# A change to a kernel

A Trainium2 kernel in raw Bass. Each change is traced through the code before it is run; then its result is given, and at the end why.

## The inputs

The reference program's inputs, by name, type and shape:

~~~text
x: float32 [64, 256, 256]
ctx_1024: float32 [64, 120, 256]
g_xattn: float32 [2]
g_ffn: float32 [2]
L0_xattn_Wq: float32 [1024, 256]
L0_xattn_Wk: float32 [1024, 256]
L0_xattn_Wv: float32 [1024, 256]
L0_xattn_Wo: float32 [256, 1024]
L0_xattn_bo: float32 [256]
L0_ffn_gate_w: float32 [256, 8]
L0_ffn_gate_b: float32 [8]
L0_ffn_expert_w: float32 [8, 256, 256]
L0_ffn_expert_b: float32 [8, 256]
L1_xattn_wq: float32 [256, 256]
L1_xattn_bq: float32 [256]
L1_xattn_wk: float32 [256, 256]
L1_xattn_bk: float32 [256]
L1_xattn_wv: float32 [256, 256]
L1_xattn_bv: float32 [256]
L1_xattn_wo: float32 [256, 256]
L1_xattn_bo: float32 [256]
L1_ffn_router_indices: int32 [512, 2]
L1_ffn_routing_weights: float32 [512, 8]
L1_ffn_gate_up_proj: float32 [8, 256, 512]
L1_ffn_gate_up_proj_bias: float32 [8, 512]
L1_ffn_down_proj: float32 [8, 256, 256]
L1_ffn_down_proj_bias: float32 [8, 256]
~~~

## The kernel

This version passes the check below. Parts that the changes do not touch are left out, as marked.

~~~python
from contextlib import ExitStack
import concourse.bass as bass
from concourse import mybir
F32 = mybir.dt.float32
F32R = mybir.dt.float32r
I32 = mybir.dt.int32
ALU = mybir.AluOpType
ACT = mybir.ActivationFunctionType
AX_X = mybir.AxisListType.X
P = 128
B, S, D = 64, 256, 256
NK = 120
T = S // P
KD = D // P
H = 16
DH0, DH1 = 64, 16
INNER = H * DH0
NPAIR = H // 2
QUADS = H // 4
HR1 = 32 // DH1
HPM = P // DH1
ROWS4 = 4
NE = 8
NTOK = 512
TT = NTOK // P
EPS = 1e-5
THRESHOLD = 0.1
SWIGLU_ALPHA, LIMIT = 1.702, 7.0
SCALE0, SCALE1 = DH0 ** -0.5, DH1 ** -0.5
ORDER = (
    ("x_st", 0), ("n_load", 0), ("z_hi", 1), ("n_stat", 0), ("y_ffn", 0), ("y_k", 0), ("y_ffn", 1), ("y_v", 0),
    ("z_out", 0), ("x_pv", 0), ("x_mul", 0), ("y_ffn", 2), ("x_pv", 1), ("n_norm", 0), ("y_ffn", 3), ("x_st", 1),
    ("x_pv", 2), ("x_mul", 1), ("x_hi", 0), ("x_mul", 2), ("x_hi", 1), ("y_ffn", 4), ("x_pv", 3), ("y_ffn", 5),
    ("x_mul", 3), ("x_hi", 2), ("x_pv", 4), ("x_mul", 4), ("x_hi", 3), ("x_hi", 4), ("y_ffn", 6), ("x_pv", 5),
    ("y_ffn", 7), ("y_stat3", 0), ("n_ctx", 0), ("n_tr", 0), ("y_norm3", 0), ("x_mul", 5), ("n_k", 0), ("x_pv", 6),
    ("y_tr3", 0), ("p_load", 0), ("x_hi", 5), ("n_k", 1), ("x_pv", 7), ("x_mul", 6), ("x_hi", 6), ("x_mul", 7),
    ("y_q", 0), ("x_hi", 7), ("n_v", 0), ("y_res", 0), ("x_out", 0), ("y_max", 0), ("x_out", 1), ("x_out", 2),
    ("y_max", 1), ("x_out", 3), ("n_res", 0), ("p_stat", 0), ("y_maxt", 0), ("n_q", 0), ("n_q", 1), ("y_maxt", 1),
    ("p_norm", 0), ("n_q", 2), ("n_max", 0), ("n_q", 3), ("p_tr2", 0), ("y_st", 0), ("n_max", 1), ("n_max", 2),
    ("p_gate", 0), ("n_max", 3), ("n_maxt", 0), ("p_lg", 0), ("y_st", 1), ("n_maxt", 1), ("y_pv", 0), ("p_wt", 0),
    ("y_mul", 0), ("y_pv", 1), ("n_v", 1), ("p_eb", 0), ("y_mul", 1), ("y_hi", 0), ("p_ctx", 0),
)
AHEAD = {"n": 1, "x": 0, "p": 0, "y": -1, "z": -2}
FILLS = ("n_ctx", "n_tr", "n_k", "n_v", "n_q", "n_max", "n_maxt", "p_tr2", "p_gate", "p_lg", "p_ctx", "p_wt", "p_eb",
         "x_pv", "z_out", "y_pv", "y_k", "y_v", "y_ffn", "y_tr3", "y_q", "y_max", "y_maxt")
NG = 4
def ring_jobs():
    jobs = []
    for name, k in ORDER:
        if name in FILLS:
            each = {"n_max": 2, "y_max": ROWS4}.get(name, 1)
            jobs += [(name, each * k + o) for o in range(each)]
    return jobs
JOBS = ring_jobs()
BANK = {job: at % NG for at, job in enumerate(JOBS)}
def fills(bank, j):
    return [job for job in JOBS if BANK[job] == bank and 0 <= j + AHEAD[job[0][0]] < B]
BEFORE = [{j: sum(len(fills(bank, u)) for u in range(-1, j)) for j in range(-1, B + 2)} for bank in range(NG)]
X_K, X_V, X_Q, X_MAX, X_MAXT = ([(name, c) for c in range(n)] for name, n in (
    ("n_k", 2), ("n_v", 2), ("n_q", 4), ("n_max", 8), ("n_maxt", 2)))
X_CTX, X_TR, Y_TR2, Y_GATE, Y_LG, Y_CTX, Y_WT, Y_EB, Y_K, Y_V, Y_TR3, Y_Q = ((name, 0) for name in (
    "n_ctx", "n_tr", "p_tr2", "p_gate", "p_lg", "p_ctx", "p_wt", "p_eb", "y_k", "y_v", "y_tr3", "y_q"))
X_PV, Y_PV, Y_OUT = [("x_pv", p) for p in range(NPAIR)], [("y_pv", m) for m in range(KD)], ("z_out", 0)
Y_FFN, Y_MAX, Y_MAXT = ([(name, j) for j in range(n)] for name, n in (("y_ffn", 8), ("y_max", 8), ("y_maxt", 2)))
def steps(x, y, n, p, z):
    batch = {"x": x, "y": y, "n": n, "p": p, "z": z}
    return [(name, k, batch[name[0]]) for name, k in ORDER if batch[name[0]] is not None]
class Signal:
    def __init__(self, sem, per):
        self.sem, self.per = sem, per
    def wait(self, eng, i, k):
        value = i * self.per + k
        if isinstance(value, int) and value <= 0:
            return
        eng.wait_ge(self.sem, value)
class Ring:
    def __init__(self, banks, filled, emptied):
        self.banks, self.filled, self.emptied = banks, filled, emptied
    def bank(self, job):
        return self.banks[BANK[job]]
    def count(self, i, job):
        bank, ahead = BANK[job], AHEAD[job[0][0]]
        j = i - ahead if isinstance(i, int) else 2
        mine = fills(bank, j)
        value = BEFORE[bank][j] + mine.index(job) + 1
        return value if isinstance(i, int) else i * len(mine) + (value - (2 + ahead) * len(mine))
    def reached(self, eng, sems, job, value):
        if not isinstance(value, int) or value > 0:
            eng.wait_ge(sems[BANK[job]], value)
    def to_fill(self, eng, i, job, *used):
        jobs = job if isinstance(job, list) else [job]
        for job in jobs:
            self.reached(eng, self.emptied, job, self.count(i, job) - 1)
        self.all_empty(eng, i, [u for u in used if BANK[u] not in [BANK[job] for job in jobs]])
    def full(self, eng, i, job):
        self.reached(eng, self.filled, job, self.count(i, job))
    def empty(self, eng, i, job):
        self.reached(eng, self.emptied, job, self.count(i, job))
    def all_empty(self, eng, i, jobs):
        for bank in range(NG):
            last = [job for job in jobs if BANK[job] == bank]
            if last:
                self.empty(eng, i, max(last, key=lambda job: (-AHEAD[job[0][0]], JOBS.index(job))))
    def has_filled(self, ins, job):
        ins.then_inc(self.filled[BANK[job]], 1)
    def has_emptied(self, ins, job):
        ins.then_inc(self.emptied[BANK[job]], 1)
def flamingo_stack(nc, x, ctx, gates, wq, wk, wv, wo, bo, gate_b, ew, eb, w1, w1k, w1v, bqkv1, bo1,
                   router_idx, router_w, gu, gu_b, dn, dn_b, out):
    es = ExitStack()
    with es:
        def sb(name, shape, dt=F32):
            return es.enter_context(nc.sbuf_tensor(name, shape, dt))
        def pb(name):
            return es.enter_context(nc.psum_tensor(name, [P, 512], F32))
        def sem(name):
            return es.enter_context(nc.semaphore(name))
        def signal(name, per=1):
            return Signal(sem(name), per)
        def pair(name, shape):
            return sb(name + "_hi", shape, F32R), sb(name + "_lo", shape, F32R)
# ... lines 122 to 126 left out
        w1k_s, w1v_s = sb("w1k_s", [P, KD, D]), sb("w1v_s", [P, KD, D])
        eb3 = sb("eb3", [P, D], F32R)
        stage = (wk_s, wv_s)
        def w1q_s(n):
            return w1_s[n][:, 0:KD * D].rearrange("p (k n) -> p k n", k=KD)
        def w1o_s(n):
            return w1_s[n][:, KD * D:2 * KD * D].rearrange("p (k n) -> p k n", k=KD)
# ... lines 134 to 140 left out
        bqkv1_s = sb("bqkv1_s", [P, 3, KD])
        neg_half, eps = sb("neg_half", [P, TT]), sb("eps", [P, T])
        x_in = sb("x_in", [P, T, D])
        x_res = sb("x_res", [P, T, D])
        x_st6, x_mv, x_rstd = sb("x_st6", [P, T, 6]), sb("x_mv", [P, T, 2]), sb("x_rstd", [P, 2, T])
        xT = pair("xT", [P, KD, S])
        q = pair("q", [P, NPAIR, S])
        kT = pair("kT", [P, NPAIR, NK])
        kmx, half = sb("kmx", [P, NPAIR, 2, NK], F32R), sb("half", [P, 2])
        vx = sb("vx", [P, H, P])
        x_nm, x_nmT = sb("x_nm", [P, T, P]), sb("x_nmT", [P, S], F32R)
        xn = sb("xn", [P, T, D])
        ctx_in, ctxT = sb("ctx_in", [NK, D]), sb("ctxT", [P, KD, NK])
        prob = sb("prob", [NK, 2, 2, 2, S])
        an, inv = sb("an", [P, 3, S]), sb("inv", [64, 2, 2 * S])
        x1 = sb("x1", [P, T, D])
        y_st6, y_mv, y_rstd = sb("y_st6", [P, T, 6]), sb("y_mv", [P, T, 2]), sb("y_rstd", [P, 2, T])
        yT = pair("yT", [P, KD, S])
        lg_w, lg_n, lgT = sb("lg_w", [P, T, P]), sb("lg_n", [P, 4, T]), sb("lgT", [P, S])
        lg = lg_w[:, :, 0:NE]
        wT = sb("wT", [P, S], F32R)
        q1 = pair("q1", [P, KD, S])
        k1 = pair("k1", [P, KD, NK])
# ... lines 164 to 172 left out
        scores = es.enter_context(nc.psum_tensor("scores", [P, ROWS4, 512], F32))
        pv = [scores[:, 2, :], scores[:, 3, :]]
        stage_in = [sem("stage_in0"), sem("stage_in1")]
        small_in = sem("small_in")
        last_in = sem("last_in")
        split_hi, split_lo = sem("split_hi"), sem("split_lo")
        gate_zeroed = sem("gate_zeroed")
        tanh_done, const_done, setup_done = sem("tanh_done"), sem("const_done"), sem("setup_done")
        ring = Ring(g_banks, [sem(f"filled{n}") for n in range(NG)], [sem(f"emptied{n}") for n in range(NG)])
        x_loaded, ctx_loaded, ctx1_loaded = (signal("x_loaded", 16), signal("ctx_loaded", 16),
                                             signal("ctx1_loaded", 16))
        x_stats, x_rs, x_resd, x_normed = (signal("x_stats", 2), signal("x_rs", 2), signal("x_resd"),
                                           signal("x_normed"))
        x_hi = signal("x_hi", 7)
        x_kmx = signal("x_kmx", 2)
        x_scored, x_probs = signal("x_scored", QUADS), signal("x_probs", QUADS)
        x_logged = signal("x_logged", NPAIR)
        x_recip = signal("x_recip", NPAIR)
        x_out_in, x_made = signal("x_out_in"), signal("x_made")
        x_attn_hi, x_attn_lo = signal("x_attn_hi", NPAIR), signal("x_attn_lo", NPAIR)
        y_stats, y_rs, y_resd, y_normed = (signal("y_stats", 4), signal("y_rs", 4), signal("y_resd"),
                                           signal("y_normed", 2))
        y_hi, y_kmask = signal("y_hi", 4), signal("y_kmask", 1)
# ... lines 196 to 206 left out
        out_rows = out.rearrange("b (t p) d -> b p t d", p=P)
        def flat(a):
            return a.rearrange("p k n -> p (k n)")
        wv_f, wk_f = flat(wv_s[:]), flat(wk_s[:])
# ... lines 211 to 219 left out
        M_COEF = 1 + 3 * TT
# ... lines 221 to 224 left out
        block = es.enter_context(nc.Block())
        def run(eng, table):
            def one(*batches):
                for name, k, i in steps(*batches):
                    if name in table:
                        table[name](i, k)
            one(None, None, 0, None, None)
            one(0, None, 1, 0, None)
            one(1, 0, 2, 1, None)
            one(2, 1, 3, 2, 0)
            with eng.Fori(3, B - 1) as i:
                one(i, i - 1, i + 1, i, i - 2)
            one(B - 1, B - 2, None, B - 1, B - 3)
            one(None, B - 1, None, None, B - 2)
            one(None, None, None, None, B - 1)
# ... lines 240 to 242 left out
        NSPLIT = len(splits)
        def staged(n):
            return flat(stage[n % 2][:])[:, 0:splits[n][0].shape[1]]
        EB_ROWS = (0, 32, 64)
        SMALL = 16 * 11
        ZEROED, CONST = 10, 13
        SET_UP = 6
        @block.sync
        def _(sp):
            for n in range(NSPLIT):
                if n >= 2:
                    sp.wait_ge(split_lo, n - 1)
                sp.dma_start(staged(n), splits[n][0]).then_inc(stage_in[n % 2], 16)
                if n == 0:
                    for dst, src in ((tg, gates), (bo_tg, bo), (bo1_tg, bo1)):
                        sp.dma_start(dst[:], src.partition_broadcast(P)).then_inc(small_in, 16)
                    for dst, src in ((gate_b_s, gate_b), (bqkv1_s[:], bqkv1), (rw_s, router_w), (idx_s, router_idx), (gu_b_s, gu_b)):
                        sp.dma_start(dst[:], src).then_inc(small_in, 16)
                    sp.wait_ge(const_done, ZEROED)
                    for r in EB_ROWS:
                        sp.dma_start(eb_s[r:r + NE, :], eb).then_inc(small_in, 16)
            sp.dma_start(w1k_s[:], w1k).then_inc(last_in, 16)
            sp.dma_start(w1v_s[:], w1v).then_inc(last_in, 16)
            sp.wait_ge(split_lo, NSPLIT)
            sp.dma_start(wk_s[:], wk).then_inc(last_in, 16)
            sp.dma_start(wv_s[:], wv).then_inc(last_in, 16)
            def y_out(i, _):
                ring.empty(sp, i, Y_OUT)
                sp.dma_start(out_rows[i], y_x3[:]).then_inc(y_stored.sem, 16)
            run(sp, {"z_out": y_out})
            sp.wait_ge(y_stored.sem, 16 * B)
            for b in range(NTOK // S):
                sp.dma_start(xm[:, b * T:(b + 1) * T, :], out_rows[b]).then_inc(m_in, 16)
            sp.wait_ge(m_zeroed, 1)
            sp.dma_start(eb_s[0:NE, :], dn_b).then_inc(m_in, 16)
            for e in range(NE):
                if e >= 2:
                    sp.wait_ge(m_up, KD * (e - 1))
                sp.dma_start(gu_s[e % 2], gu[e]).then_inc(m_gu_in[e % 2], 16)
                if e >= 2:
                    sp.wait_ge(m_down, e)
                sp.dma_start(dn_s[e % 2][:], dn[e]).then_inc(m_dn_in[e % 2], 16)
            sp.wait_ge(m_acc, 1 + NE)
            for b in range(NTOK // S):
                sp.dma_start(out_rows[b], xm[:, b * T:(b + 1) * T, :]).then_inc(m_stored, 16)
            sp.wait_ge(m_stored, 16 * (NTOK // S))
        @block.gpsimd
        def _(pool):
# ... lines 291 to 293 left out
            g.iota(expert_no[:], pattern=[[1, NE]], base=0, channel_multiplier=0,
                   allow_small_or_imprecise_dtypes=True).then_inc(const_done, 1)
            g.memset(vx[:], 1.0).then_inc(const_done, 1)
            pool.wait_ge(const_done, ZEROED)
            g.affine_select(out=ident[:], in_=ident[:], compare_op=ALU.not_equal, fill=1.0, base=0,
# ... lines 299 to 304 left out
            def rstd(mv, rs, stats, k_stats, done, k, i):
                stats.wait(pool, i, k_stats)
                g.tensor_tensor(rs[:, 0, :], mv[:, :, 1], eps[:], ALU.add).then_inc(done.sem, 1)
                done.wait(pool, i, k + 1)
                g.tensor_tensor(rs[:, 1, :], rs[:, 0, :], neg_half[:, 0:T], ALU.pow).then_inc(done.sem, 1)
            def n_norm(i, _):
                rstd(x_mv, x_rstd, x_stats, 2, x_rs, 0, i)
            def n_res(i, _):
                x_loaded.wait(pool, i, 16)
                x_made.wait(pool, i, 0)
                g.tensor_tensor(x_res[:], x_in[:], bo_tg[:].unsqueeze(1).broadcast_to([P, T, D]),
                                ALU.add).then_inc(x_resd.sem, 1)
            def y_norm2(i, _):
                rstd(y_mv, y_rstd, y_stats, 2, y_rs, 0, i)
            def y_stat3(i, _):
                rstd(y_mv, y_rstd, y_stats, 4, y_rs, 2, i)
            def y_res(i, _):
                y_stored.wait(pool, i, 0)
                g.tensor_tensor(y_x3[:], x1[:], bo1_tg[:].unsqueeze(1).broadcast_to([P, T, D]),
                                ALU.add).then_inc(y_resd.sem, 1)
            def y_k(i, _):
                ring.empty(pool, i, Y_K)
                for part in range(2):
                    last = g.tensor_tensor(
                        kbd1[part][:], k1[part][:].bitcast(F32).unsqueeze(2).broadcast_to([P, KD, HR1, NK]),
                        own_row[:].unsqueeze(1).unsqueeze(3).broadcast_to([P, KD, HR1, NK]), ALU.mult)
                last.then_inc(y_kmask.sem, 1)
            def x_k(i, c):
                x_hi.wait(pool, i, 2 + c)
                g.tensor_tensor(kmx[:, 4 * c:4 * c + 4, :, :],
                                kT[0][:, 4 * c:4 * c + 4, :].bitcast(F32).unsqueeze(2).broadcast_to([P, 4, 2, NK]),
                                half[:].unsqueeze(1).unsqueeze(3).broadcast_to([P, 4, 2, NK]),
                                ALU.mult).then_inc(x_kmx.sem, 1)
            def x_lo(i, p):
                x_attn_hi.wait(pool, i, p + 1)
                g.tensor_tensor(q[1][:, p, :], an[:, p % 3, :], q[0][:, p, :].bitcast(F32),
                                ALU.subtract).then_inc(x_attn_lo.sem, 1)
# ... lines 342 to 352 left out
        def _(act):
            a = nc.scalar
            for n in range(NSPLIT):
                act.wait_ge(stage_in[n % 2], 16 * (n // 2 + 1))
                a.copy(splits[n][1], staged(n)).then_inc(split_hi, 1)
            act.wait_ge(small_in, SMALL)
            a.activation(tg[:], tg[:], ACT.Tanh).then_inc(tanh_done, 1)
# ... lines 360 to 371 left out
            a.copy(ident_r[0:64, :], ident[0:64, 0:NPAIR])
            a.copy(ident_r[64:128, :], ident[64:128, 64:64 + NPAIR]).then_inc(setup_done, 1)
            def hi_of(done, i, job, cols, dst):
                ring.full(act, i, job)
                a.copy(dst, ring.bank(job)[:, 0:cols]).then_inc(done.sem, 1)
            def x_tr(i, _):
                hi_of(x_hi, i, X_TR, KD * S, flat(xT[0][:]))
            def x_ctx(i, _):
                ring.full(act, i, X_CTX)
                ring.has_emptied(a.copy(flat(ctxT[:]), ring.bank(X_CTX)[:, 0:KD * NK]), X_CTX)
            def y_ctx(i, _):
                ring.full(act, i, Y_CTX)
                ring.has_emptied(a.copy(flat(ctxT[:]), ring.bank(Y_CTX)[:, 0:KD * NK]), Y_CTX)
            def n_load(i, _):
                x_resd.wait(act, i, 0)
                act.dma_start(x_in[:], x_rows[i]).then_inc(x_loaded.sem, 16)
                act.dma_start(ctx_in[:], ctx[i]).then_inc(ctx_loaded.sem, 16)
            def p_load(i, _):
                act.dma_start(ctx_in[:], ctx[i]).then_inc(ctx1_loaded.sem, 16)
            def x_k(i, c):
                hi_of(x_hi, i, X_K[c], 4 * NK, flat(kT[0][:, 4 * c:4 * c + 4, :]))
            def x_v(i, c):
                ring.full(act, i, X_V[c])
                ring.has_emptied(a.copy(vx[0:NK, 8 * c:8 * c + 8, 0:DH0],
                                      ring.bank(X_V[c])[0:NK, :].rearrange("p (h d) -> p h d", d=DH0)), X_V[c])
            def x_q(i, c):
                hi_of(x_hi, i, X_Q[c], 2 * S, flat(q[0][:, 2 * c:2 * c + 2, :]))
            def y_tr(job):
                return lambda i, _: hi_of(y_hi, i, job, KD * S, flat(yT[0][:]))
            def biased_hi(i, job, cols, dst, b):
                ring.full(act, i, job)
                for m in range(KD):
                    last = a.activation(dst[:, m, :], ring.bank(job)[:, m * cols:(m + 1) * cols], ACT.Identity,
                                        bias=bqkv1_s[:, b, m:m + 1])
                last.then_inc(y_hi.sem, 1)
            def y_k(i, _):
                y_kmask.wait(act, i, 0)
                biased_hi(i, Y_K, NK, k1[0], 1)
            def y_q(i, _):
                biased_hi(i, Y_Q, S, q1[0], 0)
            def y_v(i, _):
                ring.full(act, i, Y_V)
                ring.has_emptied(a.copy(vx1_rows[0:NK, :, 0:DH1],
                                        ring.bank(Y_V)[0:NK, 0:D].rearrange("p (h d) -> p h d", d=DH1)), Y_V)
            def y_gate(i, _):
                ring.full(act, i, Y_GATE)
                ring.has_emptied(a.activation(lgT[0:NE, :], ring.bank(Y_GATE)[0:NE, 0:S], ACT.Identity, bias=gate_b_s[:]),
                               Y_GATE)
            def y_lg(i, _):
                ring.empty(act, i, Y_LG)
                a.activation(lg, lg, ACT.Exp).then_inc(y_exp.sem, 1)
            def y_wt(i, _):
                ring.full(act, i, Y_WT)
                for r in (EB_ROWS[0], EB_ROWS[2]):
                    last = a.copy(wT[r:r + NE, :], ring.bank(Y_WT)[0:NE, 0:S])
                last.then_inc(y_wt_hi.sem, 1)
            def x_maxt_copy(i, t):
                ring.full(act, i, X_MAXT[t])
                ring.has_emptied(a.copy(x_nmT[:, t * P:(t + 1) * P], ring.bank(X_MAXT[t])[:, 0:P]), X_MAXT[t])
            def y_maxt_copy(i, t):
                ring.full(act, i, Y_MAXT[t])
                ring.has_emptied(a.copy(y_nmT[:, t * P:(t + 1) * P], ring.bank(Y_MAXT[t])[:, 0:P]), Y_MAXT[t])
            def exp(e, banks, scale, done):
                a.activation(prob[:, e % 2].rearrange("p o u s -> p (o u s)"),
                             scores[0:NK, banks, :].rearrange("p o c -> p (o c)"), ACT.Exp, scale=scale).then_inc(done.sem, 1)
            def x_st(i, g):
                for e in (2 * g, 2 * g + 1):
                    x_scored.wait(act, i, e + 1)
                    if e >= 2:
                        ring.full(act, i, X_PV[2 * e - 3])
                    exp(e, slice(e % 2 * 2, e % 2 * 2 + 2), SCALE0, x_probs)
            def y_st(i, m):
                y_scored.wait(act, i, m + 1)
                for e in (2 * m, 2 * m + 1):
                    if e == 2:
                        ring.full(act, i, Y_PV[0])
                    exp(e, slice(e % 2 * 2, e % 2 * 2 + 2), SCALE1, y_probs)
            def invert(sums, dst, logged, inverted, i, k):
                a.activation(dst, sums, ACT.Ln).then_inc(logged.sem, 1)
                logged.wait(act, i, k)
                a.activation(dst, dst, ACT.Exp, scale=-1.0).then_inc(inverted.sem, 1)
            def x_pv(i, p):
                ring.full(act, i, X_PV[p])
                if p >= 2:
                    ring.empty(act, i, X_PV[p - 2])
                invert(ring.bank(X_PV[p])[64:128, :], inv[:, p % 2, :], x_logged, x_recip, i, p + 1)
            def x_attn_split(i, p):
                ring.empty(act, i, X_PV[p])
                a.copy(q[0][:, p, :], an[:, p % 3, :]).then_inc(x_attn_hi.sem, 1)
            def y_attn_split(i, m):
                y_attn.wait(act, i, m + 1)
                a.activation(q1[0][:, m, :], an[:, m, :], ACT.Identity,
                             bias=bqkv1_s[:, 2, m:m + 1]).then_inc(y_attn_hi.sem, 1)
            run(act, {"n_load": n_load, "p_load": p_load, "n_tr": x_tr, "n_ctx": x_ctx, "n_k": x_k, "n_v": x_v,
                      "n_q": x_q, "p_tr2": y_tr(Y_TR2), "p_ctx": y_ctx, "y_k": y_k, "y_v": y_v, "p_gate": y_gate, "p_lg": y_lg,
                      "p_wt": y_wt, "y_tr3": y_tr(Y_TR3), "y_q": y_q, "n_maxt": x_maxt_copy, "y_maxt": y_maxt_copy,
                      "x_st": x_st, "y_st": y_st,
                      "x_pv": x_pv, "x_hi": x_attn_split, "y_hi": y_attn_split, "z_hi": y_attn_split})
            for k in range(KD):
                act.wait_ge(m_tr, k + 1)
                a.copy(xmT[:, k, :], pv[k]).then_inc(m_trc, 1)
            act.wait_ge(m_tr, KD + 1)
            act.wait_ge(m_rs, 3)
            a.copy(m_cT[0:NE, :], xg[0][0:NE, :]).then_inc(m_trc, 1)
            for n in range(KD * NE):
                act.wait_ge(m_gate, n + 1)
# ... lines 478 to 481 left out
        def _(pe):
# ... lines 483 to 487 left out
            def products(out_, terms, first=True, last=True):
                n = 0
                for lhsT, rhs in terms:
                    for u, v in ((0, 0), (1, 0), (0, 1)):
                        n += 1
                        ins = t_.matmul(out_, lhsT[u], rhs[v], start=first and n == 1,
                                        stop=last and n == 3 * len(terms))
                return ins
            def products32(out_, terms):
                for n, (lhsT, rhs) in enumerate(terms):
                    ins = t_.matmul(out_, lhsT, rhs, start=n == 0, stop=n == len(terms) - 1)
                return ins
            def both(parts, *at):
                return parts[0][at], parts[1][at]
            ALL = slice(None)
            def transposes(job, src, normed, k_normed):
                def step(i, _):
                    normed.wait(pe, i, k_normed)
                    ring.to_fill(pe, i, job)
                    for k in range(KD):
                        for t in range(T):
                            ins = t_.transpose(ring.bank(job)[:, k * S + t * P:k * S + (t + 1) * P],
                                               src[:, t, k * P:(k + 1) * P], ident[:])
                    ring.has_filled(ins, job)
                return step
            def ctx_transposes(job, src, loaded):
                def step(i, _):
                    loaded.wait(pe, i, 16)
                    ring.to_fill(pe, i, job)
                    for k in range(KD):
                        ins = t_.transpose(ring.bank(job)[:, k * NK:(k + 1) * NK], src[:, k * P:(k + 1) * P],
                                           ident[0:NK, 0:NK])
                    ring.has_filled(ins, job)
                return step
            def x_k(i, c):
                ring.to_fill(pe, i, X_K[c], X_CTX)
                for m in range(4):
                    col = (4 * c + m) * P
                    ins = products32(ring.bank(X_K[c])[:, m * NK:(m + 1) * NK],
                                     [(wk_s[:, k, col:col + P], ctxT[:, k, :]) for k in range(KD)])
                ring.has_filled(ins, X_K[c])
            def x_v(i, c):
                ring.to_fill(pe, i, X_V[c], X_CTX)
                ins = products32(ring.bank(X_V[c])[0:NK, :],
                                 [(ctxT[:, k, :], wv_s[:, k, 512 * c:512 * (c + 1)]) for k in range(KD)])
                ring.has_filled(ins, X_V[c])
            def x_q(i, c):
                ring.to_fill(pe, i, X_Q[c], X_TR)
                for m in range(2):
                    col = slice((2 * c + m) * P, (2 * c + m + 1) * P)
                    ins = products(ring.bank(X_Q[c])[:, m * S:(m + 1) * S],
                                   [(both(wq_s, ALL, k, col), both(xT, ALL, k, ALL)) for k in range(KD)])
                ring.has_filled(ins, X_Q[c])
            def x_max(i, n):
# ... lines 542 to 544 left out
                for job, pairs in zip(X_MAX[2 * n:2 * n + 2], ((0, 1), (2, 3))):
# ... lines 546 to 548 left out
                    ring.has_filled(ins, job)
            def y_max(i, t):
                jobs = Y_MAX[ROWS4 * t:ROWS4 * (t + 1)]
                y_kmask.wait(pe, i, 1)
# ... lines 553 to 560 left out
            def x_maxt_in_(i, t):
                ring.to_fill(pe, i, X_MAXT[t], *X_MAX[4 * t:4 * t + 4])
                ins = t_.transpose(ring.bank(X_MAXT[t])[:, 0:P], x_nm[:, t, :], ident[:])
                ring.has_filled(ins, X_MAXT[t])
            def y_maxt_in_(i, t):
                ring.to_fill(pe, i, Y_MAXT[t], *Y_MAX[ROWS4 * t:ROWS4 * (t + 1)])
                ins = t_.transpose(ring.bank(Y_MAXT[t])[:, 0:P], y_nm[:, t, :], ident[:])
                ring.has_filled(ins, Y_MAXT[t])
# ... lines 569 to 582 left out
            def x_st(i, g):
                ring.all_empty(pe, i, X_MAXT)
                for e in (2 * g, 2 * g + 1):
                    if g >= 1:
                        x_probs.wait(pe, i, e - 1)
                    scores_of_quad(e, lambda rows, p: both(kT, rows, p, ALL),
                                   lambda rows, p: both(q, rows, p, ALL), x_nmT).then_inc(x_scored.sem, 1)
            def y_st(i, m):
                ring.all_empty(pe, i, Y_MAXT)
                if m == 0:
                    x_made.wait(pe, min(i, B - 2) if isinstance(i, int) else i, 2)
                else:
                    y_probs.wait(pe, i, 2)
# ... lines 596 to 600 left out
                            t_.matmul(scores[0:NK, j, cols], kbd1[a][rows, m, h, :], q1[b][rows, m, :],
                                      start=a + b == 0, stop=False)
                    for j in range(ROWS4):
                        rows, c = slice(32 * j, 32 * j + 32), HR1 * m + h
                        ins = t_.matmul(scores[0:NK, j, cols], ident_y[rows, c:c + 1].broadcast_to([32, NK]),
                                        y_nmT[rows, :], start=False, stop=True)
                ins.then_inc(y_scored.sem, 1)
            def x_pv(i, p):
                x_probs.wait(pe, i, p // 2 + 1)
                ring.to_fill(pe, i, X_PV[p], *(X_V if p == 0 else ()))
                for o in range(2):
                    ins = t_.matmul(ring.bank(X_PV[p])[:, o * S:(o + 1) * S], vx[0:NK, 2 * p + o, :], prob[:, p // 2 % 2, o, p % 2, :],
                                    start=True, stop=True)
                ring.has_filled(ins, X_PV[p])
            def y_pv(i, m):
                y_probs.wait(pe, i, 2 * m + 2)
                ring.to_fill(pe, i, Y_PV[m], Y_V)
                for h in range(HR1):
                    for j in range(ROWS4):
                        ins = t_.matmul(ring.bank(Y_PV[m])[32 * j:32 * j + 32, h * S:(h + 1) * S],
                                        vx1_rows[0:NK, HPM * m + HR1 * j + h, :], prob[:, j // 2, j % 2, h, :],
                                        start=True, stop=True)
                ring.has_filled(ins, Y_PV[m])
            def x_out(i, c):
                t, k0 = c // 2, (c % 2) * 4
                x_attn_lo.wait(pe, i, k0 + 4)
                ins = products(scores[:, 0, t * D:(t + 1) * D],
                               [(both(q, ALL, k, slice(t * P, (t + 1) * P)), both(wo_s, ALL, k, ALL))
                                for k in range(k0, k0 + 4)], first=k0 == 0, last=k0 == 4)
                if c == 3:
                    ins.then_inc(x_out_in.sem, 1)
            def y_k(i, _):
                ring.to_fill(pe, i, Y_K, Y_CTX)
                for m in range(KD):
                    ins = products32(ring.bank(Y_K)[:, m * NK:(m + 1) * NK],
                                     [(w1k_s[:, k, m * P:(m + 1) * P], ctxT[:, k, :]) for k in range(KD)])
                ring.has_filled(ins, Y_K)
            def y_v(i, _):
                ring.to_fill(pe, i, Y_V, Y_CTX)
                ins = products32(ring.bank(Y_V)[0:NK, 0:D], [(ctxT[:, k, :], w1v_s[:, k, :]) for k in range(KD)])
                ring.has_filled(ins, Y_V)
            def y_gate(i, _):
                ring.to_fill(pe, i, Y_GATE, Y_TR2)
                ring.has_filled(products(ring.bank(Y_GATE)[:, 0:S],
                                       [(both(gate_s, ALL, k, ALL), both(yT, ALL, k, ALL))
                                        for k in range(KD)]), Y_GATE)
            def y_lg(i, _):
                ring.to_fill(pe, i, Y_LG, Y_GATE)
                for t in range(T):
                    ins = t_.transpose(ring.bank(Y_LG)[:, t * P:(t + 1) * P], lgT[:, t * P:(t + 1) * P], ident[:])
                ring.has_filled(ins, Y_LG)
            def y_wt(i, _):
                y_gated.wait(pe, i, 9)
                ring.to_fill(pe, i, Y_WT)
                for t in range(T):
                    ins = t_.transpose(ring.bank(Y_WT)[:, t * P:(t + 1) * P], lg_w[:, t, :], ident[:])
                ring.has_filled(ins, Y_WT)
            def y_eb(i, _):
                ring.to_fill(pe, i, Y_EB, Y_WT)
                for t in range(T):
                    ins = t_.matmul(ring.bank(Y_EB)[:, t * D:(t + 1) * D], wT[:, t * P:(t + 1) * P], eb3[:],
                                    start=True, stop=True)
                ring.has_filled(ins, Y_EB)
            def y_ffn(i, j):
                t, n = j % T, j // T
                ring.to_fill(pe, i, Y_FFN[j], Y_TR2)
                ins = products(ring.bank(Y_FFN[j])[:], [(both(yT, ALL, k, slice(t * P, (t + 1) * P)),
                                                        both(ew_s, ALL, k, slice(2 * D * n, 2 * D * (n + 1))))
                                                       for k in range(KD)])
                ring.has_filled(ins, Y_FFN[j])
            def y_q(i, _):
                ring.to_fill(pe, i, Y_Q, Y_TR3)
                for m in range(KD):
                    col = slice(m * P, (m + 1) * P)
                    ins = products(ring.bank(Y_Q)[:, m * S:(m + 1) * S],
                                   [((w1q_s(0)[:, k, col], w1q_s(1)[:, k, col]), both(yT, ALL, k, ALL))
                                    for k in range(KD)])
                ring.has_filled(ins, Y_Q)
            def y_out(i, _):
                y_attn_lo.wait(pe, i, 2)
                ring.to_fill(pe, i, Y_OUT)
                for t in range(T):
                    ins = products(ring.bank(Y_OUT)[:, t * D:(t + 1) * D],
                                   [(both(q1, ALL, k, slice(t * P, (t + 1) * P)),
                                     (w1o_s(0)[:, k, :], w1o_s(1)[:, k, :])) for k in range(KD)])
                ring.has_filled(ins, Y_OUT)
            run(pe, {
                "n_tr": transposes(X_TR, xn, x_normed, 1),
                "n_ctx": ctx_transposes(X_CTX, ctx_in, ctx_loaded),
                "p_ctx": ctx_transposes(Y_CTX, ctx_in, ctx1_loaded),
                "n_k": x_k, "n_v": x_v, "n_q": x_q, "p_tr2": transposes(Y_TR2, xn, y_normed, 1),
                "y_k": y_k, "y_v": y_v, "p_gate": y_gate, "p_lg": y_lg, "n_max": x_max, "p_wt": y_wt, "p_eb": y_eb,
                "y_ffn": y_ffn, "n_maxt": x_maxt_in_, "x_st": x_st, "y_st": y_st,
                "x_pv": x_pv, "y_pv": y_pv, "y_tr3": transposes(Y_TR3, xn, y_normed, 2), "y_q": y_q,
                "y_max": y_max, "y_maxt": y_maxt_in_, "x_out": x_out, "z_out": y_out})
            pe.wait_ge(m_norm, 3)
            for k in range(KD):
                for t in range(TT):
                    ins = t_.transpose(pv[k][:, t * P:(t + 1) * P], xmn[:, t, k * P:(k + 1) * P],
# ... lines 700 to 756 left out
            def statistics(src, st6, mv, stats):
                for t in range(T):
                    ins = v.bn_stats(st6[:, t, :], src[:, t, :])
                ins.then_inc(stats.sem, 1)
                dve.drain()
                for t in range(T):
                    ins = v.bn_aggr(mv[:, t, :], st6[:, t, :])
                ins.then_inc(stats.sem, 1)
            def normalise(src, mv, rs, dst, normed):
                for t in range(T):
                    ins = v.tensor_scalar(dst[:, t, :], src[:, t, :], mv[:, t, 0:1], rs[:, 1, t:t + 1],
                                          ALU.subtract, ALU.mult)
                ins.then_inc(normed.sem, 1)
            def n_stat(i, _):
                x_loaded.wait(dve, i, 16)
                statistics(x_in, x_st6, x_mv, x_stats)
            def n_norm(i, _):
                x_rs.wait(dve, i, 2)
                normalise(x_in, x_mv, x_rstd, xn, x_normed)
            def p_stat(i, _):
                x_made.wait(dve, i, 1)
                statistics(x1, y_st6, y_mv, y_stats)
            def p_norm(i, _):
                y_rs.wait(dve, i, 2)
                normalise(x1, y_mv, y_rstd, xn, y_normed)
            def y_stat3(i, _):
                ring.all_empty(dve, i, Y_FFN[6:8])
                statistics(x1, y_st6, y_mv, y_stats)
            def y_norm3(i, _):
                y_rs.wait(dve, i, 4)
                normalise(x1, y_mv, y_rstd, xn, y_normed)
            def lo_of(done, k, i, job, cols, dst, hi):
                done.wait(dve, i, k)
                ring.has_emptied(v.tensor_tensor(dst, ring.bank(job)[:, 0:cols], hi.bitcast(F32), ALU.subtract), job)
            def x_tr(i, _):
                lo_of(x_hi, 1, i, X_TR, KD * S, flat(xT[1][:]), flat(xT[0][:]))
            def x_k(i, c):
                lo_of(x_hi, 2 + c, i, X_K[c], 4 * NK, flat(kT[1][:, 4 * c:4 * c + 4, :]), flat(kT[0][:, 4 * c:4 * c + 4, :]))
            def normalised(pvo, k, dst):
                for o in range(2):
                    cols = slice(o * S, (o + 1) * S)
                    ins = v.tensor_tensor(dst[64 * o:64 * o + 64, :], pvo[0:64, cols], inv[:, k, cols], ALU.mult)
                return ins
            def x_mul(i, p):
                x_recip.wait(dve, i, p + 1)
                if p >= 3:
                    x_attn_lo.wait(dve, i, p - 2)
                ring.has_emptied(normalised(ring.bank(X_PV[p]), p % 2, an[:, p % 3, :]), X_PV[p])
# ... lines 805 to 814 left out
            def x_q(i, c):
                lo_of(x_hi, 4 + c, i, X_Q[c], 2 * S, flat(q[1][:, 2 * c:2 * c + 2, :]),
                      flat(q[0][:, 2 * c:2 * c + 2, :]))
            def y_tr(job, k):
                return lambda i, _: lo_of(y_hi, k, i, job, KD * S, flat(yT[1][:]), flat(yT[0][:]))
            def biased_lo(i, k, job, cols, parts, b):
                y_hi.wait(dve, i, k)
                for m in range(KD):
                    ins = v.scalar_tensor_tensor(out=parts[1][:, m, :], in0=ring.bank(job)[:, m * cols:(m + 1) * cols],
                                                 scalar=bqkv1_s[:, b, m:m + 1], in1=parts[0][:, m, :].bitcast(F32),
                                                 op0=ALU.add, op1=ALU.subtract)
                ring.has_emptied(ins, job)
            def y_k(i, _):
                y_kmask.wait(dve, i, 0)
                biased_lo(i, 2, Y_K, NK, k1, 1)
            def y_q(i, _):
                biased_lo(i, 4, Y_Q, S, q1, 0)
            def maxima(job, heads):
                ring.full(dve, *job)
                ring.has_emptied(v.tensor_reduce(heads, ring.bank(job[1])[:, 0:4 * NK].rearrange("p (h n) -> p h n", h=4),
                                                 AX_X, ALU.max, negate=True), job[1])
            def x_max(i, n):
                t, c = n // 2, n % 2
                by_pair = x_nm[:, t, :].rearrange("p (o k) -> p k o", o=2)
                for j in range(2):
                    maxima((i, X_MAX[2 * n + j]), by_pair[:, 4 * c + 2 * j:4 * c + 2 * j + 2, :])
            def y_max(i, t):
                for j in range(ROWS4):
                    maxima((i, Y_MAX[ROWS4 * t + j]), y_nm[:, t, 32 * j:32 * j + KD * HR1])
            def over_experts(a):
                return a.unsqueeze(2).broadcast_to([P, T, NE])
            def y_gate(i, _):
                done = y_gated
                ring.full(dve, i, Y_LG)
                logits = ring.bank(Y_LG)[:, 0:T * P].rearrange("p (t e) -> p t e", t=T)[:, :, 0:NE]
                v.tensor_reduce(lg_n[:, 0, :], logits, AX_X, ALU.max, negate=True).then_inc(done.sem, 1)
                done.wait(dve, i, 1)
                ring.has_emptied(v.tensor_tensor(lg, logits, over_experts(lg_n[:, 0, :]), ALU.add), Y_LG)
                ring.empty(dve, i, Y_LG)
                y_exp.wait(dve, i, 1)
                v.tensor_reduce(lg_n[:, 1, :], lg, AX_X, ALU.add).then_inc(done.sem, 1)
                done.wait(dve, i, 2)
                v.reciprocal(lg_n[:, 2, :], lg_n[:, 1, :]).then_inc(done.sem, 1)
                done.wait(dve, i, 3)
                v.tensor_tensor(lg, lg, over_experts(lg_n[:, 2, :]), ALU.mult).then_inc(done.sem, 1)
                done.wait(dve, i, 4)
                v.scalar_tensor_tensor(out=lg, in0=lg, scalar=THRESHOLD, in1=lg,
                                       op0=ALU.is_ge, op1=ALU.mult).then_inc(done.sem, 1)
                done.wait(dve, i, 5)
                v.tensor_reduce(lg_n[:, 1, :], lg, AX_X, ALU.add).then_inc(done.sem, 1)
                done.wait(dve, i, 6)
                v.scalar_tensor_tensor(out=lg_n[:, 3, :], in0=lg_n[:, 1, :], scalar=0.0, in1=lg_n[:, 1, :],
                                       op0=ALU.is_equal, op1=ALU.add).then_inc(done.sem, 1)
                done.wait(dve, i, 7)
                v.reciprocal(lg_n[:, 2, :], lg_n[:, 3, :]).then_inc(done.sem, 1)
                done.wait(dve, i, 8)
                v.scalar_tensor_tensor(out=lg, in0=lg, scalar=tg[:, 2:3], in1=over_experts(lg_n[:, 2, :]),
                                       op0=ALU.mult, op1=ALU.mult).then_inc(done.sem, 1)
            def y_wt(i, _):
                y_wt_hi.wait(dve, i, 1)
                lo_rows = slice(EB_ROWS[1], EB_ROWS[1] + NE)
                ring.has_emptied(v.tensor_tensor(wT[lo_rows, :], ring.bank(Y_WT)[0:NE, 0:S], wT[0:NE, :].bitcast(F32),
                                               ALU.subtract), Y_WT)
            def y_eb(i, _):
                ring.full(dve, i, Y_EB)
                ring.has_emptied(v.tensor_tensor(flat(x1[:]), ring.bank(Y_EB)[:], flat(x1[:]), ALU.add), Y_EB)
# ... lines 881 to 893 left out
            def y_attn_split(i, m):
                y_attn_hi.wait(dve, i, m + 1)
                v.scalar_tensor_tensor(out=q1[1][:, m, :], in0=an[:, m, :], scalar=bqkv1_s[:, 2, m:m + 1],
                                       in1=q1[0][:, m, :].bitcast(F32), op0=ALU.add,
                                       op1=ALU.subtract).then_inc(y_attn_lo.sem, 1)
            def x_out(i, c):
                if c == 3:
                    x_resd.wait(dve, i, 1)
                    y_resd.wait(dve, i, 0)
                    x_out_in.wait(dve, i, 1)
                    v.scalar_tensor_tensor(out=flat(x1[:]), in0=scores[:, 0, :], scalar=tg[:, 0:1], in1=flat(x_res[:]),
                                           op0=ALU.mult, op1=ALU.add).then_inc(x_made.sem, 1)
            def y_out(i, _):
                y_resd.wait(dve, i, 1)
                ring.full(dve, i, Y_OUT)
                ring.has_emptied(v.scalar_tensor_tensor(out=flat(y_x3[:]), in0=ring.bank(Y_OUT)[:], scalar=tg[:, 1:2],
                                                        in1=flat(y_x3[:]), op0=ALU.mult, op1=ALU.add), Y_OUT)
# ... lines 911 to 941 left out
            def add_down(t, scalar):
                dst, src = xm[:, t, :], scores[:, t // 2, (t % 2) * D:(t % 2 + 1) * D]
                if scalar is None:
                    return v.tensor_tensor(dst, src, dst, ALU.add)
                return v.scalar_tensor_tensor(out=dst, in0=src, scalar=scalar, in1=dst, op0=ALU.mult, op1=ALU.add)
# ... lines 947 to 951 left out
            def add_expert(e):
                dve.wait_ge(m_down, e + 2)
                for t in range(TT):
                    ins = add_down(t, coef[:, e, t:t + 1])
                ins.then_inc(m_acc, 1)
                dve.wait_ge(m_acc, e + 2)
# ... lines 958 to 978 left out
def kernel(**inputs):
# ... lines 980 to 985 left out
    def rows(w):
        return _np.ascontiguousarray(w.reshape(-1, P, w.shape[-1]).transpose(1, 0, 2))
    def columns(b):
        return b.reshape(-1, P).T
# ... lines 990 to 1011 left out
    for name in order:
        v = _np.ascontiguousarray(arrays[name])
        maps[f"in_{name}"] = v
        args.append(nc.dram_tensor(f"in_{name}", v.shape, _mybir.dt.from_np(v.dtype), kind="ExternalInput").ap())
    args.append(nc.dram_tensor("out_0", (B, S, D), F32, kind="ExternalOutput").ap())
# ... lines 1017 to 1020 left out
~~~

## The check

Each version is built for the chip and then run in the instruction-level simulator with its race detector on. The run must end, and the outputs must be finite and agree with the reference within bounds. A version can fail by a data race, a semaphore race, a deadlock, NaN or inf, wrong values, a read of memory that it has not written, or a refusal by the build. The simulator fills memory that was never written with NaN and refuses most reads of bytes that still belong to an earlier tile.

## Change 1, to the kernel above

~~~diff
--- before.py
+++ after.py
@@ -32,16 +32,16 @@
     ("z_out", 0), ("x_pv", 0), ("x_mul", 0), ("y_ffn", 2), ("x_pv", 1), ("n_norm", 0), ("y_ffn", 3), ("x_st", 1),
     ("x_pv", 2), ("x_mul", 1), ("x_hi", 0), ("x_mul", 2), ("x_hi", 1), ("y_ffn", 4), ("x_pv", 3), ("y_ffn", 5),
     ("x_mul", 3), ("x_hi", 2), ("x_pv", 4), ("x_mul", 4), ("x_hi", 3), ("x_hi", 4), ("y_ffn", 6), ("x_pv", 5),
-    ("y_ffn", 7), ("y_stat3", 0), ("n_ctx", 0), ("n_tr", 0), ("y_norm3", 0), ("x_mul", 5), ("n_k", 0), ("x_pv", 6),
-    ("y_tr3", 0), ("p_load", 0), ("x_hi", 5), ("n_k", 1), ("x_pv", 7), ("x_mul", 6), ("x_hi", 6), ("x_mul", 7),
-    ("y_q", 0), ("x_hi", 7), ("n_v", 0), ("y_res", 0), ("x_out", 0), ("y_max", 0), ("x_out", 1), ("x_out", 2),
-    ("y_max", 1), ("x_out", 3), ("n_res", 0), ("p_stat", 0), ("y_maxt", 0), ("n_q", 0), ("n_q", 1), ("y_maxt", 1),
-    ("p_norm", 0), ("n_q", 2), ("n_max", 0), ("n_q", 3), ("p_tr2", 0), ("y_st", 0), ("n_max", 1), ("n_max", 2),
-    ("p_gate", 0), ("n_max", 3), ("n_maxt", 0), ("p_lg", 0), ("y_st", 1), ("n_maxt", 1), ("y_pv", 0), ("p_wt", 0),
-    ("y_mul", 0), ("y_pv", 1), ("n_v", 1), ("p_eb", 0), ("y_mul", 1), ("y_hi", 0), ("p_ctx", 0),
+    ("y_ffn", 7), ("y_stat3", 0), ("p_hold", 0), ("n_ctx", 0), ("n_tr", 0), ("y_norm3", 0), ("x_mul", 5), ("n_k", 0),
+    ("x_pv", 6), ("y_tr3", 0), ("x_hi", 5), ("n_k", 1), ("x_pv", 7), ("x_mul", 6), ("x_hi", 6), ("x_mul", 7),
+    ("y_q", 0), ("x_hi", 7), ("n_v", 0), ("n_vx", 0), ("y_res", 0), ("x_out", 0), ("y_max", 0), ("x_out", 1),
+    ("x_out", 2), ("y_max", 1), ("x_out", 3), ("n_res", 0), ("p_stat", 0), ("y_maxt", 0), ("n_q", 0), ("n_q", 1),
+    ("y_maxt", 1), ("p_norm", 0), ("n_q", 2), ("n_max", 0), ("n_q", 3), ("p_tr2", 0), ("y_st", 0), ("n_max", 1),
+    ("n_max", 2), ("p_gate", 0), ("n_max", 3), ("n_maxt", 0), ("p_lg", 0), ("y_st", 1), ("n_maxt", 1), ("y_pv", 0),
+    ("p_wt", 0), ("y_mul", 0), ("y_pv", 1), ("n_v", 1), ("n_vx", 1), ("p_eb", 0), ("y_mul", 1), ("y_hi", 0),
 )
 AHEAD = {"n": 1, "x": 0, "p": 0, "y": -1, "z": -2}
-FILLS = ("n_ctx", "n_tr", "n_k", "n_v", "n_q", "n_max", "n_maxt", "p_tr2", "p_gate", "p_lg", "p_ctx", "p_wt", "p_eb",
+FILLS = ("n_ctx", "n_tr", "n_k", "n_v", "n_q", "n_max", "n_maxt", "p_tr2", "p_gate", "p_lg", "p_wt", "p_eb",
          "x_pv", "z_out", "y_pv", "y_k", "y_v", "y_ffn", "y_tr3", "y_q", "y_max", "y_maxt")
 NG = 4
 def ring_jobs():
@@ -58,8 +58,8 @@
 BEFORE = [{j: sum(len(fills(bank, u)) for u in range(-1, j)) for j in range(-1, B + 2)} for bank in range(NG)]
 X_K, X_V, X_Q, X_MAX, X_MAXT = ([(name, c) for c in range(n)] for name, n in (
     ("n_k", 2), ("n_v", 2), ("n_q", 4), ("n_max", 8), ("n_maxt", 2)))
-X_CTX, X_TR, Y_TR2, Y_GATE, Y_LG, Y_CTX, Y_WT, Y_EB, Y_K, Y_V, Y_TR3, Y_Q = ((name, 0) for name in (
-    "n_ctx", "n_tr", "p_tr2", "p_gate", "p_lg", "p_ctx", "p_wt", "p_eb", "y_k", "y_v", "y_tr3", "y_q"))
+X_CTX, X_TR, Y_TR2, Y_GATE, Y_LG, Y_WT, Y_EB, Y_K, Y_V, Y_TR3, Y_Q = ((name, 0) for name in (
+    "n_ctx", "n_tr", "p_tr2", "p_gate", "p_lg", "p_wt", "p_eb", "y_k", "y_v", "y_tr3", "y_q"))
 X_PV, Y_PV, Y_OUT = [("x_pv", p) for p in range(NPAIR)], [("y_pv", m) for m in range(KD)], ("z_out", 0)
 Y_FFN, Y_MAX, Y_MAXT = ([(name, j) for j in range(n)] for name, n in (("y_ffn", 8), ("y_max", 8), ("y_maxt", 2)))
 def steps(x, y, n, p, z):
@@ -147,10 +147,11 @@
         q = pair("q", [P, NPAIR, S])
         kT = pair("kT", [P, NPAIR, NK])
         kmx, half = sb("kmx", [P, NPAIR, 2, NK], F32R), sb("half", [P, 2])
-        vx = sb("vx", [P, H, P])
+        vx, v_new = sb("vx", [P, H, P]), sb("v_new", [NK, 2, H // 2 * DH0])
         x_nm, x_nmT = sb("x_nm", [P, T, P]), sb("x_nmT", [P, S], F32R)
         xn = sb("xn", [P, T, D])
         ctx_in, ctxT = sb("ctx_in", [NK, D]), sb("ctxT", [P, KD, NK])
+        ctx_y = sb("ctx_y", [P, KD, NK])
         prob = sb("prob", [NK, 2, 2, 2, S])
         an, inv = sb("an", [P, 3, S]), sb("inv", [64, 2, 2 * S])
         x1 = sb("x1", [P, T, D])
@@ -179,8 +180,8 @@
         gate_zeroed = sem("gate_zeroed")
         tanh_done, const_done, setup_done = sem("tanh_done"), sem("const_done"), sem("setup_done")
         ring = Ring(g_banks, [sem(f"filled{n}") for n in range(NG)], [sem(f"emptied{n}") for n in range(NG)])
-        x_loaded, ctx_loaded, ctx1_loaded = (signal("x_loaded", 16), signal("ctx_loaded", 16),
-                                             signal("ctx1_loaded", 16))
+        x_loaded, ctx_loaded = signal("x_loaded", 16), signal("ctx_loaded", 16)
+        ctx_held, v_moved = signal("ctx_held", 16), signal("v_moved", 32)
         x_stats, x_rs, x_resd, x_normed = (signal("x_stats", 2), signal("x_rs", 2), signal("x_resd"),
                                            signal("x_normed"))
         x_hi = signal("x_hi", 7)
@@ -269,7 +270,19 @@
             def y_out(i, _):
                 ring.empty(sp, i, Y_OUT)
                 sp.dma_start(out_rows[i], y_x3[:]).then_inc(y_stored.sem, 16)
-            run(sp, {"z_out": y_out})
+            def hold(i, _):
+                for job in (Y_K, Y_V):
+                    if not isinstance(i, int) or i > 0:
+                        ring.full(sp, i - 1, job)
+                ring.empty(sp, i, X_CTX)
+                sp.dma_start(ctx_y[:], ctxT[:]).then_inc(ctx_held.sem, 16)
+            def x_vx(i, c):
+                if not isinstance(i, int) or i > 0:
+                    ring.full(sp, i - 1, X_PV[4 * c + 3])
+                ring.empty(sp, i, X_V[c])
+                sp.dma_start(vx[0:NK, 8 * c:8 * c + 8, 0:DH0],
+                             v_new[:, c, :].rearrange("p (h d) -> p h d", d=DH0)).then_inc(v_moved.sem, 16)
+            run(sp, {"z_out": y_out, "p_hold": hold, "n_vx": x_vx})
             sp.wait_ge(y_stored.sem, 16 * B)
             for b in range(NTOK // S):
                 sp.dma_start(xm[:, b * T:(b + 1) * T, :], out_rows[b]).then_inc(m_in, 16)
@@ -378,22 +391,18 @@
                 hi_of(x_hi, i, X_TR, KD * S, flat(xT[0][:]))
             def x_ctx(i, _):
                 ring.full(act, i, X_CTX)
+                ctx_held.wait(act, i, 0)
                 ring.has_emptied(a.copy(flat(ctxT[:]), ring.bank(X_CTX)[:, 0:KD * NK]), X_CTX)
-            def y_ctx(i, _):
-                ring.full(act, i, Y_CTX)
-                ring.has_emptied(a.copy(flat(ctxT[:]), ring.bank(Y_CTX)[:, 0:KD * NK]), Y_CTX)
             def n_load(i, _):
                 x_resd.wait(act, i, 0)
                 act.dma_start(x_in[:], x_rows[i]).then_inc(x_loaded.sem, 16)
                 act.dma_start(ctx_in[:], ctx[i]).then_inc(ctx_loaded.sem, 16)
-            def p_load(i, _):
-                act.dma_start(ctx_in[:], ctx[i]).then_inc(ctx1_loaded.sem, 16)
             def x_k(i, c):
                 hi_of(x_hi, i, X_K[c], 4 * NK, flat(kT[0][:, 4 * c:4 * c + 4, :]))
             def x_v(i, c):
+                v_moved.wait(act, i - 1, 16 * (c + 1))
                 ring.full(act, i, X_V[c])
-                ring.has_emptied(a.copy(vx[0:NK, 8 * c:8 * c + 8, 0:DH0],
-                                      ring.bank(X_V[c])[0:NK, :].rearrange("p (h d) -> p h d", d=DH0)), X_V[c])
+                ring.has_emptied(a.copy(v_new[:, c, :], ring.bank(X_V[c])[0:NK, :]), X_V[c])
             def x_q(i, c):
                 hi_of(x_hi, i, X_Q[c], 2 * S, flat(q[0][:, 2 * c:2 * c + 2, :]))
             def y_tr(job):
@@ -462,8 +471,8 @@
                 y_attn.wait(act, i, m + 1)
                 a.activation(q1[0][:, m, :], an[:, m, :], ACT.Identity,
                              bias=bqkv1_s[:, 2, m:m + 1]).then_inc(y_attn_hi.sem, 1)
-            run(act, {"n_load": n_load, "p_load": p_load, "n_tr": x_tr, "n_ctx": x_ctx, "n_k": x_k, "n_v": x_v,
-                      "n_q": x_q, "p_tr2": y_tr(Y_TR2), "p_ctx": y_ctx, "y_k": y_k, "y_v": y_v, "p_gate": y_gate, "p_lg": y_lg,
+            run(act, {"n_load": n_load, "n_tr": x_tr, "n_ctx": x_ctx, "n_k": x_k, "n_v": x_v,
+                      "n_q": x_q, "p_tr2": y_tr(Y_TR2), "y_k": y_k, "y_v": y_v, "p_gate": y_gate, "p_lg": y_lg,
                       "p_wt": y_wt, "y_tr3": y_tr(Y_TR3), "y_q": y_q, "n_maxt": x_maxt_copy, "y_maxt": y_maxt_copy,
                       "x_st": x_st, "y_st": y_st,
                       "x_pv": x_pv, "x_hi": x_attn_split, "y_hi": y_attn_split, "z_hi": y_attn_split})
@@ -607,7 +616,9 @@
                 ins.then_inc(y_scored.sem, 1)
             def x_pv(i, p):
                 x_probs.wait(pe, i, p // 2 + 1)
-                ring.to_fill(pe, i, X_PV[p], *(X_V if p == 0 else ()))
+                ring.to_fill(pe, i, X_PV[p])
+                if p % 4 == 0:
+                    v_moved.wait(pe, i, 16 * (p // 4 + 1))
                 for o in range(2):
                     ins = t_.matmul(ring.bank(X_PV[p])[:, o * S:(o + 1) * S], vx[0:NK, 2 * p + o, :], prob[:, p // 2 % 2, o, p % 2, :],
                                     start=True, stop=True)
@@ -630,14 +641,16 @@
                 if c == 3:
                     ins.then_inc(x_out_in.sem, 1)
             def y_k(i, _):
-                ring.to_fill(pe, i, Y_K, Y_CTX)
+                ctx_held.wait(pe, i, 16)
+                ring.to_fill(pe, i, Y_K)
                 for m in range(KD):
                     ins = products32(ring.bank(Y_K)[:, m * NK:(m + 1) * NK],
-                                     [(w1k_s[:, k, m * P:(m + 1) * P], ctxT[:, k, :]) for k in range(KD)])
+                                     [(w1k_s[:, k, m * P:(m + 1) * P], ctx_y[:, k, :]) for k in range(KD)])
                 ring.has_filled(ins, Y_K)
             def y_v(i, _):
-                ring.to_fill(pe, i, Y_V, Y_CTX)
-                ins = products32(ring.bank(Y_V)[0:NK, 0:D], [(ctxT[:, k, :], w1v_s[:, k, :]) for k in range(KD)])
+                ctx_held.wait(pe, i, 16)
+                ring.to_fill(pe, i, Y_V)
+                ins = products32(ring.bank(Y_V)[0:NK, 0:D], [(ctx_y[:, k, :], w1v_s[:, k, :]) for k in range(KD)])
                 ring.has_filled(ins, Y_V)
             def y_gate(i, _):
                 ring.to_fill(pe, i, Y_GATE, Y_TR2)
@@ -687,7 +700,6 @@
             run(pe, {
                 "n_tr": transposes(X_TR, xn, x_normed, 1),
                 "n_ctx": ctx_transposes(X_CTX, ctx_in, ctx_loaded),
-                "p_ctx": ctx_transposes(Y_CTX, ctx_in, ctx1_loaded),
                 "n_k": x_k, "n_v": x_v, "n_q": x_q, "p_tr2": transposes(Y_TR2, xn, y_normed, 1),
                 "y_k": y_k, "y_v": y_v, "p_gate": y_gate, "p_lg": y_lg, "n_max": x_max, "p_wt": y_wt, "p_eb": y_eb,
                 "y_ffn": y_ffn, "n_maxt": x_maxt_in_, "x_st": x_st, "y_st": y_st,
~~~

### Trace

1. The hunks, in order.
 - ORDER: `p_load` and `p_ctx` go. `p_hold` comes before `n_ctx`, and `n_vx` follows each `n_v`. FILLS loses `p_ctx`, and the name Y_CTX goes.
 - Buffers: new `v_new` [120, 2, 512] and `ctx_y` [128, 2, 120], both fp32.
 - Signals: `ctx1_loaded` goes; `ctx_held` (per 16) and `v_moved` (per 32) come.
 - SP: `hold` copies ctxT to ctx_y; `x_vx` copies v_new to vx.
 - ACT: `x_ctx` gains a wait, `y_ctx` and `p_load` go, and `x_v` writes v_new.
 - PE: `x_pv` waits on v_moved; `y_k` and `y_v` wait on ctx_held and read ctx_y; the p_ctx transposes go.

2. Does removing `p_ctx` shift the ring banks? Fill jobs before: n 20, p 6, x 8, z 1, y 24, so 59. `p_ctx` was the last, index 58. Now there are 58, and the others keep their relative order, since only non-fill steps were added. Every `at % NG` is therefore unchanged; only the wrap moves, from bank 1 (index 57) to bank 0. `fills` and `BEFORE` recompute from JOBS, so counts agree. The four consecutive fills of `y_max` still cover four banks.

3. Space: `v_new` adds 4096 bytes per partition and `ctx_y` 960. Several allocations are among the left-out lines, so no total can be formed.

4. `hold` on its first trip: p = 0 in `one(0, None, 1, 0, None)`. The guard skips `i - 1`. `ring.empty(sp, 0, X_CTX)` waits for ACT's copy into ctxT from the earlier pass. The DMA lifts ctx_held to 16. For i = 5 it waits for Y_K and Y_V of batch 4, filled in this same pass at earlier ORDER places, then for X_CTX of 5, emptied a pass earlier. For p = B-1 = 63 it waits on y batch 62, also in that pass. The symbolic form uses j = 2, where every job is live, so `i - 1` gives the same numbers.

5. Can ctx_y be overwritten while read? `y_k(4)` waits for 16*4+16 = 80, which is hold(4) done. hold(5) waits for both fills of batch 4. The Trainium skill's TensorE page says that MATMULs start and complete in program order, so the fill increment follows the reads. Only one ctx_held DMA is ever in flight, because hold(5) follows y_k(4), which followed hold(4). The DMA fills all of ctx_y from a ctxT that ACT wrote whole.

6. Can ctxT be overwritten early? `x_ctx(6)` waits ctx_held 96, that is hold(0) to hold(5). The other readers are `n_k` and `n_v` of batch 5 on PE. `ring.full(act, 6, X_CTX)` waits on a transpose that PE issues after both, and PE completes in order. Closed.

7. ctx_in loses its second load. `n_load(6)` runs on ACT after `x_ctx(5)`, whose `ring.full` waited for the last transpose reading ctx_in. So the removed Y_CTX waits are not needed for it.

8. vx: who writes the ones, and is the new writer ordered after them? Pool's memset precedes `pool.wait_ge(const_done, ZEROED)`. SP itself waits `const_done` for ZEROED before the table runs. Columns 64 to 127 stay ones; the DMA writes only 0:64. v_new is written by ACT for rows 0:120 and all 512 columns before `ring.empty(sp, i, X_V[c])` passes. PSUM is read by ACT only, and the DMA is SBUF to SBUF.

9. Can `x_vx` overwrite vx under a reader? Half c holds heads 8c to 8c+7, read by pairs 4c to 4c+3. `ring.full(sp, i - 1, X_PV[4 * c + 3])` waits for the last such pair. That is right for both halves, and for i = 0 there is no earlier reader.

10. Deadlock? SP order is z_out, p_hold, n_vx 0, n_vx 1. Each waits only on steps up to its own in ORDER or in an earlier pass. `x_v(i, c)` waits v_moved for batch i - 1; for i = 0 the values are -16 and 0, skipped. `x_pv(i)` runs a pass after `n_vx(i)`. No cycle appears.

11. v_moved: can the wait for half 0 be met by half 1? Batch 0: SP issues half 0 with +16 after X_V[0] is emptied. It then issues half 1 with +16 on the same semaphore after X_V[1] is emptied. PE at `x_pv(0, 0)` waits for `16 * (0 // 4 + 1)` = 16, and at p = 4 for 32.
 Something must order the end of half 0 before the issue of half 1. SP's waits in `x_vx(0, 1)` are only `ring.empty` of X_V[1]. ACT's `x_v(0, 1)` waits v_moved at 0, so nothing. PE's `n_v` 1 waits on ring banks and ctxT. None waits on v_moved 16.

12. The same in steady state, batch 5: half 0 takes 160 to 176, half 1 takes 176 to 192. ACT's `x_v(5, 1)` waits 4*32+32 = 160, which only shows that batch 4 landed. `ring.full(sp, 4, X_PV[7])` concerns batch 4 as well. So both DMAs of batch 5 may be in flight when PE waits for 176 at `x_pv(5, 0)`. Any sixteen of the thirty-two increments meet it.
 The Trainium skill's DMA page states that two DMAs in flight sharing one semaphore can let a wait pass before the first has landed, and that the same queue does not order completions. PE would then read heads 0 and 1 of vx while half 0 may still be writing.

13. Does another wait close that? At p = 4 the value 192 needs both, but pairs 0 to 3 have been read by then. `x_probs` and `ring.to_fill` do not involve v_moved. The old operand `X_V if p == 0` is gone and covered only ACT's work anyway. The distance in ORDER between `n_vx` 0 and `x_pv` 0 is long, so on a usual schedule half 0 has landed and the values come out right; yet distance is not an order.

14. Does the ambiguity reach across batches? Half 0 of batch 6 is issued after X_V[0] of 6 was filled by PE, and PE had passed `x_pv(5, 4)` with 192. So half 1 of batch 5 is done by then. ACT's wait of 176 in `x_v(6, 0)` is likewise passed with the count already at 192. Only the two halves of one batch are unordered.

15. Weighing: the ring renumbering, ctx_y, ctxT, ctx_in and the vx overwrite are all ordered. The one fault is the single v_moved semaphore, whose middle value either half's increments can meet, in every batch from 0. It follows from the wait structure, not from timing, so a race detector should meet it at the first `x_pv`. The stale read behind it is the same fault as a data race, but the ambiguous wait comes first. Some doubt remains over whether the simulator treats DMAs of one queue as ordered. The forecast is a semaphore race.

Verdict before the run: it fails with a semaphore race (chance of passing: 23 in 100).

### Result

The version failed with a semaphore race.

~~~text
SemaphoreRace: PE (I-1537) waits for semaphore $121 v_moved >= 16, which can be met by SP (I-78) (incremented it to 16) and also by SP (I-80) (incremented it to 32): on hardware the wait may pass after either.
~~~

## Trying a fix

Step 11 found this: I-78 and I-80 are SP's two `x_vx` DMAs of batch 0, and PE's `v_moved >= 16` is `x_pv(0, 0)`. SP must see half 0 landed before issuing half 1; one wait there also serves ACT's middle values, without another semaphore.

~~~diff
--- before.py
+++ after.py
@@ -281,4 +281,5 @@
                     ring.full(sp, i - 1, X_PV[4 * c + 3])
                 ring.empty(sp, i, X_V[c])
+                v_moved.wait(sp, i, 16 * c)
                 sp.dma_start(vx[0:NK, 8 * c:8 * c + 8, 0:DH0],
                              v_new[:, c, :].rearrange("p (h d) -> p h d", d=DH0)).then_inc(v_moved.sem, 16)
~~~

SP now waits for 32 * i + 16 before half 1, so its increments come after all those that PE's middle value counts. For c = 0 the wait is for 32 * i, already reached through `x_pv(i - 1, 4)`. SP waits only on its own issued DMA, so no cycle arises and no count or space changes. The remaining doubt is a later race in the SP copies that this message hid. Chance of passing: 88 in 100.

The patched version passed the check.

The run confirms that ordering half 1 behind half 0 clears the message, and that no later fault stops the simulator; the patched version was not run on a chip. The patch cures the fault and keeps the change. It gives up the overlap of the two halves' DMAs, and its wait for c = 0 adds nothing. A semaphore per half, each a signal per 16, would keep the overlap.

## Why change 1 failed

The rule behind the message: a wait for a count is refused where an increment that it did not count could help to meet it and is ordered neither after the wait nor after the increments that the wait counted. Here half 1's increments were such increments for PE's wait for 16. Before the change ACT wrote `vx` itself, and `x_pv` with p = 0 waited through `X_V` for those copies to be counted as emptied, so no DMA completion was involved.

A chip would be exposed too: the Trainium skill's DMA page says that two DMAs in flight on one semaphore can let a wait pass before the first has landed, measured on trn2. PE could then read `vx` that half 0 is still writing. That harm is not run here.

The trace in hindsight. The forecast of the verdict was right. Steps 11 and 12 decided it, and they hold.

Step 8 is not proved by the printed lines: "SP itself waits `const_done` for ZEROED before the table runs" is in the code, and it orders the memset of `vx` only if that memset's increment is among the first ten, since ZEROED is 10. The increment stands directly before Pool's own wait for ZEROED, but the increments ahead of it are partly in left-out lines and cannot be counted here.

Step 15's doubt, whether DMAs of one queue count as ordered, is settled: the checker does not order these two. Steps 3 and 8 lean on left-out lines. The patched version ran to the end with the orders of steps 5, 6 and 9 in place, and the check found no fault in them.

To carry over. When a change puts two DMAs per round on one semaphore and a consumer waits for the middle value, check that something waits for the first DMA to land before the second is issued; issue on the same queue does not order their completion.
